# Borrowing score banks for start-up work, splitting the mask preparation, deferring part of the turn, and reordering the late steps and the tail of the attention and linear schedule

A Trainium2 kernel in Tile, reviewed for correctness before it was run.

## The reference

~~~python
import numpy as np
import jax
import jax.numpy as jnp
def _softmax(x, axis=-1):
    return jax.nn.softmax(x, axis=axis)
def _gelu(x):
    return jax.nn.gelu(x, approximate=True)
def _silu(x):
    return jax.nn.silu(x)
def _sigmoid(x):
    return jax.nn.sigmoid(x)
def _layernorm(x, axis=-1, eps=1e-05):
    m = jnp.mean(x, axis=axis, keepdims=True)
    v = jnp.var(x, axis=axis, keepdims=True)
    return (x - m) / jnp.sqrt(v + eps)
def _scatter_add(tgt, idx, src, axis=0):
    return tgt.at[idx].add(src)
def _segment_sum(src, seg, n):
    return jax.ops.segment_sum(src, seg, n)
kernel_name = 'mk_adaln_ffn_d1_seqx_r2_d1fd78'
def setup_inputs(seed: int=0):
    np.random.seed(seed)
    _w = jnp.asarray
    def _rec_inputs():
        import jax
        import jax.numpy as jnp
        _rk = jax.random.key(seed)
        x = 7.22e-05 + 1 * jax.random.normal(jax.random.fold_in(_rk, 1), (8, 512, 1024), jnp.float32)
        _lenS = 512 - jax.random.randint(jax.random.fold_in(_rk, 7), (8,), 0, max(1, 512 // 4) + 1, jnp.int32)
        _lenS2 = 512 - jax.random.randint(jax.random.fold_in(_rk, 8), (8,), 0, max(1, 512 // 4) + 1, jnp.int32)
        cond_2048 = jax.random.bernoulli(jax.random.fold_in(_rk, 11), 0.8975, (8, 1024)).astype(jnp.float32)
        return (x, cond_2048)
    x, cond_2048 = _rec_inputs()
    def _L0_cond_setup():
        import jax, jax.numpy as jnp
        import numpy as np
        import math
        D_MODEL = 512
        NUM_HEAD = 16
        NEG_INF = -1e+30
        key = jax.random.key(seed)
        k_x, k_m, k_q, k_k, k_v = jax.random.split(key, 5)
        B, C, T = (4, D_MODEL, 1024)
        x = jax.random.normal(k_x, (B, C, T), dtype=jnp.float32)
        mask = (jax.random.uniform(k_m, (B, T)) < 0.9).astype(jnp.float32)
        limit = math.sqrt(6.0 / (C + C))
        Wq = jax.random.uniform(k_q, (C, C), minval=-limit, maxval=limit, dtype=jnp.float32)
        Wk = jax.random.uniform(k_k, (C, C), minval=-limit, maxval=limit, dtype=jnp.float32)
        Wv = jax.random.uniform(k_v, (C, C), minval=-limit, maxval=limit, dtype=jnp.float32)
        b = jnp.zeros((1,), dtype=jnp.float32)
        return {'x': x, 'mask': mask, 'Wq': Wq, 'Wk': Wk, 'Wv': Wv, 'b': b}
    _L0_cond_all = _L0_cond_setup()
    _L0_cond_in = {k: v for k, v in _L0_cond_all.items() if k in ('Wq', 'Wk', 'Wv', 'b')}
    del _L0_cond_all
    def _L0_ffn_setup():
        import jax, jax.numpy as jnp
        import numpy as np
        EPS = 1e-07
        def per_token_quant_int8(x, eps=EPS):
            absmax = jnp.max(jnp.abs(x), axis=-1, keepdims=True)
            scale = jnp.maximum(absmax, eps) / 127.0
            q = jnp.clip(jnp.round(x / scale), -128, 127).astype(jnp.int8)
            return (q, scale)
        key = jax.random.key(seed)
        k1, k2, k3, k4 = jax.random.split(key, 4)
        B, S, IN, OUT = (4, 2048, 1024, 1024)
        x = jax.random.normal(k1, (B, S, IN), dtype=jnp.float32)
        weight = jax.random.randint(k2, (OUT, IN), -127, 128, dtype=jnp.int32).astype(jnp.int8)
        w_scale = jax.random.uniform(k3, (OUT, 1), dtype=jnp.float32) * 0.01 + 0.0001
        bias = jax.random.normal(k4, (OUT,), dtype=jnp.float32)
        return {'x': x, 'weight': weight, 'w_scale': w_scale, 'bias': bias}
    _L0_ffn_all = _L0_ffn_setup()
    _L0_ffn_in = {k: v for k, v in _L0_ffn_all.items() if k in ('weight', 'w_scale', 'bias')}
    del _L0_ffn_all
    return {'x': x, 'cond_2048': cond_2048, 'L0_cond_Wq': _L0_cond_in['Wq'], 'L0_cond_Wk': _L0_cond_in['Wk'], 'L0_cond_Wv': _L0_cond_in['Wv'], 'L0_cond_b': _L0_cond_in['b'], 'L0_ffn_weight': _L0_ffn_in['weight'], 'L0_ffn_w_scale': _L0_ffn_in['w_scale'], 'L0_ffn_bias': _L0_ffn_in['bias']}
def reference(x, cond_2048, L0_cond_Wq, L0_cond_Wk, L0_cond_Wv, L0_cond_b, L0_ffn_weight, L0_ffn_w_scale, L0_ffn_bias):
    import jax
    import jax.numpy as jnp
    def _L0_cond_ref(x, mask, Wq, Wk, Wv, b):
        import jax, jax.numpy as jnp
        import numpy as np
        import math
        D_MODEL = 512
        NUM_HEAD = 16
        NEG_INF = -1e+30
        B, C, T = x.shape
        H = NUM_HEAD
        Dh = C // H
        def proj(W):
            y = jnp.einsum('oc,bct->bto', W, x)
            return y.reshape(B, T, H, Dh).transpose(0, 2, 1, 3)
        Q, K, V = (proj(Wq), proj(Wk), proj(Wv))
        att = jnp.einsum('bhqd,bhkd->bhqk', Q, K) * (1.0 / math.sqrt(Dh))
        att = att + b[0]
        m = mask[:, None, None, :]
        att = att * m + (1.0 - m) * NEG_INF
        att = jax.nn.softmax(att, axis=-1)
        y = jnp.einsum('bhqk,bhkd->bhqd', att, V)
        y = y.transpose(0, 2, 1, 3).reshape(B, T, C)
        return y.transpose(0, 2, 1)
    def _L0_ffn_ref(x, weight, w_scale, bias):
        import jax, jax.numpy as jnp
        import numpy as np
        EPS = 1e-07
        def per_token_quant_int8(x, eps=EPS):
            absmax = jnp.max(jnp.abs(x), axis=-1, keepdims=True)
            scale = jnp.maximum(absmax, eps) / 127.0
            q = jnp.clip(jnp.round(x / scale), -128, 127).astype(jnp.int8)
            return (q, scale)
        q, in_scale = per_token_quant_int8(x)
        acc = jnp.einsum('bsk,nk->bsn', q, weight, preferred_element_type=jnp.int32)
        out = acc.astype(jnp.float32) * in_scale * w_scale[:, 0] + bias
        return out.astype(jnp.float16)
    x = x + _L0_ffn_ref(_L0_cond_ref(x, cond_2048, L0_cond_Wq, L0_cond_Wk, L0_cond_Wv, L0_cond_b), L0_ffn_weight, L0_ffn_w_scale, L0_ffn_bias)
    return x
_drawn_inputs = setup_inputs
def setup_inputs(seed=0):
    import zlib
    import numpy as np
    out = dict(_drawn_inputs(seed))
    spreads = {}
    factors = {}
    for name, (base, spread) in spreads.items():
        noise = np.random.default_rng([zlib.crc32(name.encode()), seed]).standard_normal(out[name].shape)
        drawn = base * np.exp(spread * noise) if base else spread * noise
        out[name] = jnp.asarray(drawn.astype(out[name].dtype))
    for name, factor in factors.items():
        out[name] = (out[name] * factor).astype(out[name].dtype)
    return out
~~~

## The kernel before

This version passed the check below.

~~~python
import math
from contextlib import ExitStack
import concourse.bass as bass
import concourse.tile as tile
from concourse import mybir
from concourse.masks import make_identity
from concourse._compat import with_exitstack
F32 = mybir.dt.float32
F16 = mybir.dt.float16
BF = mybir.dt.bfloat16
I8 = mybir.dt.int8
I32 = mybir.dt.int32
F32R = mybir.dt.float32r
AF = mybir.ActivationFunctionType
ALU = mybir.AluOpType
AX = mybir.AxisListType
PSUM = bass.MemoryType.PSUM
P = 128
DH = 32
HG = P // DH
HALF = 512
NEG = 1e30
HIGH = 3.0e38
ROUND = 12582912.0
EPS = 1e-7
@with_exitstack
def kernel_body(
    ctx: ExitStack,
    tc: tile.TileContext,
    x: bass.AP,
    cond: bass.AP,
    condT: bass.AP,
    wqT: bass.AP,
    wkT: bass.AP,
    wvT: bass.AP,
    att_b: bass.AP,
    w8T: bass.AP,
    w_scale: bass.AP,
    bias: bass.AP,
    out: bass.AP,
):
    nc = tc.nc
    B, C, T = x.shape
    N = out.shape[2]
    NG = C // P
    NT = T // P
    NH = T // HALF
    HN = HALF // P
    n_groups = B * NG
    n_halves = n_groups * NH
    n_steps = n_halves * NT
    SG = NH * NT
    UH = HG * HN
    SCALE = 1.0 / math.sqrt(DH)
    const = ctx.enter_context(tc.tile_pool(name="const", bufs=1))
    xpool = ctx.enter_context(tc.tile_pool(name="x", bufs=5))
    mpool = ctx.enter_context(tc.tile_pool(name="mask", bufs=2))
    qkpool = ctx.enter_context(tc.tile_pool(name="qk", bufs=2))
    stack = ctx.enter_context(tc.tile_pool(name="stack", bufs=4))
    epool = ctx.enter_context(tc.tile_pool(name="e", bufs=3))
    small = ctx.enter_context(tc.tile_pool(name="small", bufs=2))
    work = ctx.enter_context(tc.tile_pool(name="work", bufs=1))
    ps_s = ctx.enter_context(tc.tile_pool(name="ps_s", bufs=2, space=PSUM))
    ps_m = ctx.enter_context(tc.tile_pool(name="ps_m", bufs=1, space=PSUM))
    ps_av = ctx.enter_context(tc.tile_pool(name="ps_av", bufs=1, space=PSUM))
    ps_job = ctx.enter_context(tc.tile_pool(name="ps_job", bufs=1, space=PSUM))
    def bank(name, dtype=F32, shape=(P, HALF)):
        return ps_job.tile(list(shape), dtype, tag="job", name=name)
    x_sb = {}
    def load_x(b, c):
        x_sb[b, c] = xpool.tile([P, T], F32, tag="x", name=f"x_{b}_{c}")
        nc.sync.dma_start(x_sb[b, c], x[b, c * P : (c + 1) * P, :])
    w_qk = {}
    def load_w(i, which):
        cols = slice(i % NG * P, (i % NG + 1) * P)
        name, src = (("wq", wqT), ("wk", wkT))[which]
        w = const.tile([P, NG, P], F32, tag=name, name=f"{name}_{i}")
        nc.sync.dma_start(w, src[:, cols].rearrange("(c p) o -> p c o", p=P))
        w_qk[i, which] = w
    wv_sb = const.tile([P, NG, C], F32, tag="wv", name="wv")
    load_w(0, 0)
    load_x(0, 0)
    load_x(0, 1)
    nb = const.tile([P, 1], F32, tag="nb", name="nb")
    nc.sync.dma_start(nb, att_b[0].partition_broadcast(P))
    cT = const.tile([P, B, NT], F32, tag="cT", name="cT")
    nc.sync.dma_start(cT, condT)
    nc.vector.tensor_scalar(nb, nb, NEG, None, ALU.add)
    ident = const.tile([P, P], BF, tag="ident", name="ident")
    make_identity(nc, ident)
    ones_b = const.tile([P, P], BF, tag="ones_b", name="ones_b")
    nc.gpsimd.memset(ones_b, 1.0)
    ones_f = const.tile([P, DH], F32, tag="ones_f", name="ones_f")
    nc.gpsimd.memset(ones_f, 1.0)
    rounding = const.tile([P, 2], F32, tag="rounding", name="rounding")
    nc.gpsimd.memset(rounding[:, 0:1], ROUND)
    nc.gpsimd.memset(rounding[:, 1:2], -ROUND)
    parts = []
    for a in range(2):
        part = const.tile([P, HN, HG, DH], BF, tag=f"part{a}", name=f"part{a}")
        nc.gpsimd.memset(part, 0.0)
        parts.append(part)
    w8_sb = const.tile([P, NT, N], BF, tag="w8", name="w8_sb")
    ws_sb = const.tile([P, N], F32, tag="ws", name="ws_sb")
    bias_sb = const.tile([P, N], F32, tag="bias", name="bias_sb")
    def load_ffn():
        nc.sync.dma_start(ws_sb, w_scale[0].partition_broadcast(P))
        nc.sync.dma_start(bias_sb, bias[0].partition_broadcast(P))
        for k in range(NT):
            w8 = work.tile([P, N // 4], I32, tag=("o", "o16")[k % 2], name=f"w8raw_{k}")
            nc.sync.dma_start(w8, w8T[k * P : (k + 1) * P, :])
            nc.gpsimd.tensor_copy(w8_sb[:, k, :], w8.bitcast(I8))
    masks = {}
    def load_mask(b):
        raw = work.tile([P, T], F32, tag="xr", name=f"mask_{b}")
        nc.sync.dma_start(raw, cond[b].partition_broadcast(P))
        masks[b] = raw
    def prepare_mask(b):
        raw = masks[b]
        top = mpool.tile([P, 1], F32, tag="top", name=f"top_{b}")
        nc.vector.tensor_reduce(top, raw, AX.X, ALU.max)
        row = mpool.tile([P, T], BF, tag="row", name=f"row_{b}")
        nc.vector.tensor_scalar(row, raw, top, nb, ALU.subtract, ALU.mult)
        kbias = mpool.tile([P, NT], F32, tag="kbias", name=f"kbias_{b}")
        nc.vector.tensor_scalar(kbias, cT[:, b, :], top, nb, ALU.subtract, ALU.mult)
        masks[b] = row, top, kbias
    full = {}
    splits = {}
    def project(i, which, h, part):
        b, g = divmod(i, NG)
        name = "qk"[which]
        w = w_qk[i, which]
        cols = slice(h * HALF, (h + 1) * HALF)
        if part == 0:
            jobs[name] = bank(f"{name}ps_{i}_{h}")
        acc = jobs[name]
        for c in range(part * NG // 2, (part + 1) * NG // 2):
            nc.tensor.matmul(acc, w[:, c, :], x_sb[b, c][:, cols], start=(c == 0), stop=(c == NG - 1))
        if part == 0:
            return
        if h == 0:
            high = work.tile([P, T], F32R, tag=f"{name}h", name=f"{name}h_{i}")
            low = work.tile([P, T], F32R, tag=f"{name}l", name=f"{name}l_{i}")
            splits[i, which] = high, low
        high, low = splits[i, which]
        f = qkpool.tile([P, HALF], F32, tag=f"{name}{h}", name=f"{name}f_{i}_{h}")
        full[i, which, h] = f
        top = masks[b][1]
        for dst in (high[:, cols], f):
            if which == 0:
                nc.scalar.activation(dst, acc, AF.Copy, scale=top)
            else:
                nc.scalar.copy(dst, acc)
        def rest():
            if which == 0:
                nc.vector.scalar_tensor_tensor(
                    low[:, cols], acc, top, high[:, cols].bitcast(F32), ALU.mult, ALU.subtract
                )
            else:
                nc.vector.tensor_tensor(
                    low[:, cols], acc, high[:, cols].bitcast(F32), ALU.subtract
                )
        later.append(rest)
    v_sb = {}
    def project_v(i, h, part):
        b, g = divmod(i, NG)
        HK = NT // 2
        if part == 0:
            jobs["v"] = bank(f"vps_{i}_{h}", shape=(P, HK, P))
        if h == 0 and part == 0:
            v_sb[i] = work.tile([P, NT, P], F32, tag="v", name=f"v_{i}", bufs=2)
        acc = jobs["v"]
        for t in range(part * HK // 2, (part + 1) * HK // 2):
            k = h * HK + t
            for c in range(NG):
                nc.tensor.matmul(
                    acc[:, t, :],
                    x_sb[b, c][:, k * P : (k + 1) * P],
                    wv_sb[:, c, g * P : (g + 1) * P],
                    start=(c == 0),
                    stop=(c == NG - 1),
                )
        if part == 1:
            nc.scalar.copy(v_sb[i][:, h * HK : (h + 1) * HK, :], acc)
    stacks = {}
    def stack_head(i, j, which):
        order = ((0, 0, 1, 1), (0, 1, 0, 1))[which]
        high_low = splits[i, which]
        s = stack.tile([P, T], F32R, tag="qk"[which], name=f"{'qk'[which]}s_{i}_{j}")
        for a, part in enumerate(order):
            nc.sync.dma_start(
                s[a * DH : (a + 1) * DH, :].bitcast(F32),
                high_low[part][j * DH : (j + 1) * DH, :].bitcast(F32),
            )
        stacks[i, j, which] = s
    tops = {}
    def maxima(k):
        X, u = divmod(k, UH)
        i, h = divmod(X, NH)
        j, n = divmod(u, HN)
        q, kk = stacks[i, j, 0], stacks[i, j, 1]
        row = masks[i // NG][0]
        if u == 0:
            tops[X] = small.tile([P, HN, HG], F32, tag="tops", name=f"tops_{X}")
        acc = ps_m.tile([P, NH, HALF], F32, tag="m", name=f"mps_{k}")
        n0 = h * HN + n
        for a in range(NH):
            nc.tensor.matmul(
                acc[:, a, :],
                q[:, n0 * P : (n0 + 1) * P],
                kk[:, a * HALF : (a + 1) * HALF],
                start=True,
                stop=True,
            )
        rest = work.tile([P, T], BF, tag="rest", name=f"rest_{k}")
        nc.vector.tensor_tensor_reduce(
            out=rest,
            in0=acc.rearrange("p h t -> p (h t)"),
            in1=row,
            scale=-1.0,
            scalar=HIGH,
            op0=ALU.add,
            op1=ALU.min,
            accum_out=tops[X][:, n, j : j + 1],
        )
    shifts = {}
    def split_tops(X):
        left = tops.pop(X)
        part = parts[X % 2]
        for s in range(3):
            piece = part[:, :, :, s]
            nc.gpsimd.tensor_copy(piece, left)
            if s < 2:
                nc.gpsimd.tensor_tensor(left, left, piece, ALU.subtract)
    def place_tops(X):
        tr = bank(f"trps_{X}", BF, (P, HN, P))
        for n in range(HN):
            nc.tensor.transpose(tr[:, n, :], parts[X % 2][:, n].rearrange("p j r -> p (j r)"), ident)
        shifts[X] = small.tile([P, HN, P], BF, tag="shift", name=f"shift_{X}")
        nc.vector.tensor_copy(shifts[X], tr)
    exps = {}
    sums = {}
    def scores(s):
        X, kc = divmod(s, NT)
        i, h = divmod(X, NH)
        kbias = masks[i // NG][2]
        q = full[i, 0, h]
        kh, k0 = divmod(kc, HN)
        k = full[i, 1, kh]
        shift = shifts[X].rearrange("p n t -> p (n t)")
        accs = [ps_s.tile([P, 2, HALF], F32, tag="s", name=f"sps_{s}_{a}") for a in range(2)]
        for j in range(HG):
            r = slice(j * DH, (j + 1) * DH)
            nc.tensor.matmul(
                accs[j // 2][:, j % 2, :], ones_b[r, :], shift[r, :], start=True, stop=False
            )
        for j in range(HG):
            r = slice(j * DH, (j + 1) * DH)
            nc.tensor.matmul(
                accs[j // 2][:, j % 2, :],
                k[r, k0 * P : (k0 + 1) * P],
                q[r, :],
                start=False,
                stop=True,
            )
        e = epool.tile([P, HG, HALF], F32, tag="e", name=f"e_{s}")
        for a, acc in enumerate(accs):
            nc.scalar.activation(
                e[:, 2 * a : 2 * a + 2, :], acc, AF.Exp, bias=kbias[:, kc : kc + 1], scale=SCALE
            )
        exps[s] = e
    def add_up(s):
        X, kc = divmod(s, NT)
        if kc == 0:
            return
        if kc == 1:
            sums[X] = work.tile([P, HG, HALF], F32, tag="sum", name=f"sum_{X}", bufs=2)
        other = exps[s - 1] if kc == 1 else sums[X]
        pieces = HG if s % SG in (9, 15) else 1
        for a in range(pieces):
            js = slice(a * HG // pieces, (a + 1) * HG // pieces)
            nc.gpsimd.tensor_tensor(sums[X][:, js, :], other[:, js, :], exps[s][:, js, :], ALU.add)
    accs_av = {}
    ys = {}
    def product(s):
        X, kc = divmod(s, NT)
        i, h = divmod(X, NH)
        if kc == 0:
            accs_av[X] = ps_av.tile([P, HALF], F32, tag="av", name=f"av_{X}")
        for j in range(HG):
            r = slice(j * DH, (j + 1) * DH)
            nc.tensor.matmul(
                accs_av[X][r, :],
                v_sb[i][:, kc, r],
                exps[s][:, j, :],
                start=(kc == 0),
                stop=(kc == NT - 1),
            )
        if kc == NT - 1:
            if h == 0:
                ys[i] = work.tile([P, T], F32, tag="y", name=f"y_{i}", bufs=2)
            nc.scalar.copy(ys[i][:, h * HALF : (h + 1) * HALF], accs_av.pop(X))
    dens = {}
    def denominators(X):
        acc = bank(f"dps_{X}")
        for j in range(HG):
            nc.tensor.matmul(
                acc[j * DH : (j + 1) * DH, :], ones_f, sums[X][:, j, :], start=True, stop=True
            )
        del sums[X]
        dens[X] = work.tile([P, HALF], F32, tag="den", name=f"den_{X}")
        nc.vector.tensor_copy(dens[X], acc)
    def normalise(X, step):
        i, h = divmod(X, NH)
        d = dens[X]
        if step < HN:
            piece = d[:, step * P : (step + 1) * P]
            nc.vector.reciprocal(piece, piece)
        else:
            y = ys[i][:, h * HALF : (h + 1) * HALF]
            nc.vector.tensor_tensor(y, y, d, ALU.mult)
    quants = {}
    def quantise(i, step):
        y = ys[i]
        if step == 0:
            scale = small.tile([P, 1], F32, tag="scale", name=f"scale_{i}")
            nc.vector.tensor_reduce(scale, y, AX.X, ALU.max, apply_absolute_value=True)
            nc.vector.tensor_scalar(scale, scale, EPS, 1.0 / 127.0, ALU.max, ALU.mult)
            inv = small.tile([P, 1], F32, tag="inv", name=f"inv_{i}")
            nc.vector.reciprocal(inv, scale)
            quants[i] = inv, scale
        elif step == 1:
            nc.scalar.activation(y, y, AF.Identity, bias=rounding[:, 0:1], scale=quants[i][0])
        else:
            qt = work.tile([P, T], BF, tag="qt", name=f"qt_{i}")
            nc.scalar.activation(qt, y, AF.Identity, bias=rounding[:, 1:2])
            del ys[i]
            quants[i] = qt, quants[i][1]
    outs = {}
    def turn(i):
        qt, scale = quants.pop(i)
        tr = bank(f"qtps_{i}", BF, (P, NT, P))
        for k in range(NT):
            nc.tensor.transpose(tr[:, k, :], qt[:, k * P : (k + 1) * P], ident)
        qT = work.tile([P, NT, P], BF, tag="qT", name=f"qT_{i}")
        nc.vector.tensor_scalar(qT, tr, -128.0, 127.0, ALU.max, ALU.min)
        outs[i] = qT, scale
    def linear(i, h):
        b, g = divmod(i, NG)
        if h == 0:
            xr = work.tile([P, T], F32, tag="xr", name=f"xr_{i}")
            nc.sync.dma_start(xr, x[b, g * P : (g + 1) * P, :])
            o = work.tile([P, N], F32, tag="o", name=f"o_{i}")
            o16 = work.tile([P, N], F16, tag="o16", name=f"o16_{i}")
            outs[i] += xr, o, o16
        qT, scale, xr, o, o16 = outs[i]
        cols = slice(h * HALF, (h + 1) * HALF)
        acc = bank(f"fps_{i}_{h}")
        for k in range(NT):
            nc.tensor.matmul(acc, qT[:, k, :], w8_sb[:, k, cols], start=(k == 0), stop=(k == NT - 1))
        def rest():
            nc.vector.scalar_tensor_tensor(
                o[:, cols], acc, scale, ws_sb[:, cols], ALU.mult, ALU.mult
            )
        def finish():
            nc.gpsimd.tensor_tensor(o16[:, cols], o[:, cols], bias_sb[:, cols], ALU.add)
            nc.gpsimd.tensor_tensor(o[:, cols], o16[:, cols], xr[:, cols], ALU.add)
            if h == NH - 1:
                nc.sync.dma_start(out[b, g * P : (g + 1) * P, :], o)
                del outs[i]
        later.append(rest)
        next_step.append(finish)
    ctx.enter_context(
        tc.manual_schedule(
            engines={
                mybir.EngineType.PE,
                mybir.EngineType.DVE,
                mybir.EngineType.Activation,
                mybir.EngineType.Pool,
            }
        )
    )
    jobs = {}
    later = []
    next_step = []
    def flush(items):
        while items:
            items.pop(0)()
    LEAD = 1
    Q0 = 13 - 2 * SG
    def group(i):
        return 0 <= i < n_groups
    def half(X):
        return 0 <= X < n_halves
    def before_units(i, slot):
        if slot == 6 and group(i - 1):
            denominators(2 * i - 1)
        if slot == 12 and group(i):
            denominators(2 * i)
        if slot in (7, 15):
            X = 2 * i + (1 if slot == 7 else 2)
            if half(X):
                place_tops(X)
    def between_units(i, slot):
        if slot in (13, 14) and group(i + 2):
            project(i + 2, 0, 0, slot - 13)
        if slot in (0, 1) and group(i + 1):
            project(i + 1, 0, 1, slot)
        if 2 <= slot < 6 and group(i + 1):
            h, part = divmod(slot - 2, 2)
            project(i + 1, 1, h, part)
        if 8 <= slot < 12 and group(i + 1):
            h, part = divmod(slot - 8, 2)
            project_v(i + 1, h, part)
        if slot == 15 and group(i - 1):
            turn(i - 1)
        if slot in (6, 12) and group(i - 2):
            linear(i - 2, slot // 12)
    def after_units(i, slot):
        if 6 <= slot <= 10 and group(i - 1):
            normalise(2 * i - 1, slot - 6)
        if slot >= 12 and group(i):
            normalise(2 * i, slot - 12)
        if slot == 0 and group(i - 1):
            normalise(2 * i - 2, 4)
        if 11 <= slot <= 13 and group(i - 1):
            quantise(i - 1, slot - 11)
        if group(i + 1):
            b, g = divmod(i + 1, NG)
            if slot in (1, 2, 4, 6):
                stack_head(i + 1, (slot + 1) // 2 if slot > 1 else 0, 0)
            if slot in (5, 6):
                stack_head(i + 1, slot - 5, 1)
                if slot == 6:
                    stack_head(i + 1, 2, 1)
                    stack_head(i + 1, 3, 1)
            if slot in (2, 6) and group(i + 2):
                load_w(i + 2, slot // 6)
            if g == NG - 2 and slot == 13 and b + 1 < B:
                load_mask(b + 1)
            if g == NG - 1 and b + 1 < B:
                if slot == 1:
                    prepare_mask(b + 1)
                if slot == 7:
                    load_x(b + 1, 0)
                if slot == 11:
                    for c in range(1, NG):
                        load_x(b + 1, c)
    load_mask(0)
    load_x(0, 2)
    load_x(0, 3)
    load_w(0, 1)
    prepare_mask(0)
    for s in range(Q0, n_steps):
        i, slot = divmod(s, SG)
        if s >= 0:
            scores(s)
        if s >= 1:
            product(s - 1)
        late = s % NT == NT - 1
        if late and half((s + 1) // NT):
            split_tops((s + 1) // NT)
        flush(next_step)
        if late and s >= 1:
            add_up(s - 1)
        if s >= 0 and s % NT != NT - 2:
            add_up(s)
        before_units(i, slot)
        k = 2 * (s + NT + LEAD)
        if 0 <= k < n_halves * UH:
            maxima(k)
        between_units(i, slot)
        if 0 <= k < n_halves * UH:
            maxima(k + 1)
        flush(later)
        after_units(i, slot)
        if s == 8 - SG:
            load_ffn()
        if s == 3 - SG:
            nc.sync.dma_start(wv_sb, wvT.rearrange("(c p) o -> p c o", p=P))
    last = n_groups - 1
    product(n_steps - 1)
    normalise(2 * last, 4)
    denominators(2 * last + 1)
    for h in range(NH):
        linear(last - 1, h)
        flush(later)
        flush(next_step)
    for step in range(5):
        normalise(2 * last + 1, step)
    for step in range(3):
        quantise(last, step)
    turn(last)
    for h in range(NH):
        linear(last, h)
        flush(later)
        flush(next_step)
def kernel(
    x,
    cond_2048,
    L0_cond_Wq,
    L0_cond_Wk,
    L0_cond_Wv,
    L0_cond_b,
    L0_ffn_weight,
    L0_ffn_w_scale,
    L0_ffn_bias,
):
    import numpy as np
    import concourse.bacc as bacc
    from concourse.bass_utils import run_bass_kernel_spmd as run
    x = np.asarray(x)
    cond = np.asarray(cond_2048)
    B, C, T = x.shape
    n_out = np.asarray(L0_ffn_weight).shape[0]
    ins = {
        "x": x,
        "cond": cond,
        "condT": cond.reshape(B, T // P, P).transpose(2, 0, 1),
        "wqT": np.asarray(L0_cond_Wq).T,
        "wkT": np.asarray(L0_cond_Wk).T,
        "wvT": np.asarray(L0_cond_Wv).T,
        "att_b": np.asarray(L0_cond_b).reshape(1, 1),
        "w8T": np.ascontiguousarray(np.asarray(L0_ffn_weight).T).view(np.int32),
        "w_scale": np.asarray(L0_ffn_w_scale).reshape(1, n_out),
        "bias": np.asarray(L0_ffn_bias).reshape(1, n_out),
    }
    nc = bacc.Bacc("TRN2", target_bir_lowering=False, num_devices=1)
    arrays, args = {}, []
    for name, a in ins.items():
        a = np.ascontiguousarray(a)
        arrays[f"in_{name}"] = a
        args.append(
            nc.dram_tensor(
                f"in_{name}", a.shape, mybir.dt.from_np(a.dtype), kind="ExternalInput"
            ).ap()
        )
    args.append(nc.dram_tensor("out_0", (B, C, n_out), F32, kind="ExternalOutput").ap())
    with tile.TileContext(nc) as tc:
        kernel_body(tc, *args)
    r = run(nc, [arrays], core_ids=[0])
    return r.results[0]["out_0"]
~~~

## The change

The change shortens start-up and drain of a hand-scheduled attention and int8 linear pipeline. Before step 0 the score banks are idle, so projection jobs and most maxima units borrow them. Mask preparation moves the wide pass that fills `row` to the Scalar engine, as two activations, and is split over three steps, and late steps issue one maxima unit earlier. At the end, the last two exponentials go straight into the denominator matmuls instead of through the Pool sum, and the tail interleaves the remaining denominators, linear and quantise work.

~~~diff
--- before.py
+++ after.py
@@ -50,8 +50,9 @@
     n_halves = n_groups * NH
     n_steps = n_halves * NT
     SG = NH * NT
     UH = HG * HN
+    NOT_SUMMED = 2
     SCALE = 1.0 / math.sqrt(DH)
     const = ctx.enter_context(tc.tile_pool(name="const", bufs=1))
     xpool = ctx.enter_context(tc.tile_pool(name="x", bufs=5))
     mpool = ctx.enter_context(tc.tile_pool(name="mask", bufs=2))
@@ -63,9 +64,12 @@
     ps_s = ctx.enter_context(tc.tile_pool(name="ps_s", bufs=2, space=PSUM))
     ps_m = ctx.enter_context(tc.tile_pool(name="ps_m", bufs=1, space=PSUM))
     ps_av = ctx.enter_context(tc.tile_pool(name="ps_av", bufs=1, space=PSUM))
     ps_job = ctx.enter_context(tc.tile_pool(name="ps_job", bufs=1, space=PSUM))
+    early = [True]
     def bank(name, dtype=F32, shape=(P, HALF)):
+        if early[0]:
+            return ps_s.tile(list(shape), dtype, tag="s", name=name)
         return ps_job.tile(list(shape), dtype, tag="job", name=name)
     x_sb = {}
     def load_x(b, c):
         x_sb[b, c] = xpool.tile([P, T], F32, tag="x", name=f"x_{b}_{c}")
@@ -114,17 +118,25 @@
     def load_mask(b):
         raw = work.tile([P, T], F32, tag="xr", name=f"mask_{b}")
         nc.sync.dma_start(raw, cond[b].partition_broadcast(P))
         masks[b] = raw
-    def prepare_mask(b):
-        raw = masks[b]
-        top = mpool.tile([P, 1], F32, tag="top", name=f"top_{b}")
-        nc.vector.tensor_reduce(top, raw, AX.X, ALU.max)
-        row = mpool.tile([P, T], BF, tag="row", name=f"row_{b}")
-        nc.vector.tensor_scalar(row, raw, top, nb, ALU.subtract, ALU.mult)
-        kbias = mpool.tile([P, NT], F32, tag="kbias", name=f"kbias_{b}")
-        nc.vector.tensor_scalar(kbias, cT[:, b, :], top, nb, ALU.subtract, ALU.mult)
-        masks[b] = row, top, kbias
+    def prepare_mask(b, step):
+        if step == 0:
+            raw = masks[b]
+            top = mpool.tile([P, 1], F32, tag="top", name=f"top_{b}")
+            nc.vector.tensor_reduce(top, raw, AX.X, ALU.max)
+            less = mpool.tile([P, 1], F32, tag="less", name=f"less_{b}")
+            nc.vector.tensor_scalar(less, top, -1.0, None, ALU.mult)
+            kbias = mpool.tile([P, NT], F32, tag="kbias", name=f"kbias_{b}")
+            nc.vector.tensor_scalar(kbias, cT[:, b, :], top, nb, ALU.subtract, ALU.mult)
+            row = mpool.tile([P, T], BF, tag="row", name=f"row_{b}")
+            masks[b] = row, top, kbias, raw, less
+        elif step == 1:
+            _, _, _, raw, less = masks[b]
+            nc.scalar.activation(raw, raw, AF.Identity, bias=less)
+        else:
+            row, _, _, raw, _ = masks[b]
+            nc.scalar.activation(row, raw, AF.Copy, scale=nb)
     full = {}
     splits = {}
     def project(i, which, h, part):
         b, g = divmod(i, NG)
@@ -201,9 +213,10 @@
         q, kk = stacks[i, j, 0], stacks[i, j, 1]
         row = masks[i // NG][0]
         if u == 0:
             tops[X] = small.tile([P, HN, HG], F32, tag="tops", name=f"tops_{X}")
-        acc = ps_m.tile([P, NH, HALF], F32, tag="m", name=f"mps_{k}")
+        pool, tag = (ps_s, "s") if early[0] and k % 3 else (ps_m, "m")
+        acc = pool.tile([P, NH, HALF], F32, tag=tag, name=f"mps_{k}")
         n0 = h * HN + n
         for a in range(NH):
             nc.tensor.matmul(
                 acc[:, a, :],
@@ -270,14 +283,14 @@
             )
         exps[s] = e
     def add_up(s):
         X, kc = divmod(s, NT)
-        if kc == 0:
+        if kc == 0 or s >= n_steps - NOT_SUMMED:
             return
         if kc == 1:
             sums[X] = work.tile([P, HG, HALF], F32, tag="sum", name=f"sum_{X}", bufs=2)
         other = exps[s - 1] if kc == 1 else sums[X]
-        pieces = HG if s % SG in (9, 15) else 1
+        pieces = HG if s % SG in (10, 15) else 1
         for a in range(pieces):
             js = slice(a * HG // pieces, (a + 1) * HG // pieces)
             nc.gpsimd.tensor_tensor(sums[X][:, js, :], other[:, js, :], exps[s][:, js, :], ALU.add)
     accs_av = {}
@@ -302,13 +315,20 @@
             nc.scalar.copy(ys[i][:, h * HALF : (h + 1) * HALF], accs_av.pop(X))
     dens = {}
     def denominators(X):
         acc = bank(f"dps_{X}")
-        for j in range(HG):
-            nc.tensor.matmul(
-                acc[j * DH : (j + 1) * DH, :], ones_f, sums[X][:, j, :], start=True, stop=True
-            )
-        del sums[X]
+        terms = [sums.pop(X)]
+        if X == n_halves - 1:
+            terms += [exps[s] for s in range(n_steps - NOT_SUMMED, n_steps)]
+        for a, term in enumerate(terms):
+            for j in range(HG):
+                nc.tensor.matmul(
+                    acc[j * DH : (j + 1) * DH, :],
+                    ones_f,
+                    term[:, j, :],
+                    start=(a == 0),
+                    stop=(a == len(terms) - 1),
+                )
         dens[X] = work.tile([P, HALF], F32, tag="den", name=f"den_{X}")
         nc.vector.tensor_copy(dens[X], acc)
     def normalise(X, step):
         i, h = divmod(X, NH)
@@ -342,9 +362,11 @@
         tr = bank(f"qtps_{i}", BF, (P, NT, P))
         for k in range(NT):
             nc.tensor.transpose(tr[:, k, :], qt[:, k * P : (k + 1) * P], ident)
         qT = work.tile([P, NT, P], BF, tag="qT", name=f"qT_{i}")
-        nc.vector.tensor_scalar(qT, tr, -128.0, 127.0, ALU.max, ALU.min)
+        later.append(
+            lambda: nc.vector.tensor_scalar(qT, tr, -128.0, 127.0, ALU.max, ALU.min)
+        )
         outs[i] = qT, scale
     def linear(i, h):
         b, g = divmod(i, NG)
         if h == 0:
@@ -438,10 +460,10 @@
                 load_w(i + 2, slot // 6)
             if g == NG - 2 and slot == 13 and b + 1 < B:
                 load_mask(b + 1)
             if g == NG - 1 and b + 1 < B:
-                if slot == 1:
-                    prepare_mask(b + 1)
+                if slot < 3:
+                    prepare_mask(b + 1, slot)
                 if slot == 7:
                     load_x(b + 1, 0)
                 if slot == 11:
                     for c in range(1, NG):
@@ -449,29 +471,35 @@
     load_mask(0)
     load_x(0, 2)
     load_x(0, 3)
     load_w(0, 1)
-    prepare_mask(0)
+    for step in range(3):
+        prepare_mask(0, step)
     for s in range(Q0, n_steps):
         i, slot = divmod(s, SG)
+        if s == 0:
+            early[0] = False
         if s >= 0:
             scores(s)
+        k = 2 * (s + NT + LEAD)
+        units = 0 <= k < n_halves * UH
+        late = s % NT == NT - 1
+        if late and units:
+            maxima(k)
         if s >= 1:
             product(s - 1)
-        late = s % NT == NT - 1
         if late and half((s + 1) // NT):
             split_tops((s + 1) // NT)
         flush(next_step)
         if late and s >= 1:
             add_up(s - 1)
         if s >= 0 and s % NT != NT - 2:
             add_up(s)
         before_units(i, slot)
-        k = 2 * (s + NT + LEAD)
-        if 0 <= k < n_halves * UH:
+        if units and not late:
             maxima(k)
         between_units(i, slot)
-        if 0 <= k < n_halves * UH:
+        if units:
             maxima(k + 1)
         flush(later)
         after_units(i, slot)
         if s == 8 - SG:
@@ -479,19 +507,22 @@
         if s == 3 - SG:
             nc.sync.dma_start(wv_sb, wvT.rearrange("(c p) o -> p c o", p=P))
     last = n_groups - 1
     product(n_steps - 1)
+    denominators(2 * last + 1)
     normalise(2 * last, 4)
-    denominators(2 * last + 1)
-    for h in range(NH):
-        linear(last - 1, h)
-        flush(later)
-        flush(next_step)
     for step in range(5):
         normalise(2 * last + 1, step)
-    for step in range(3):
+    linear(last - 1, 0)
+    quantise(last, 0)
+    flush(later)
+    linear(last - 1, 1)
+    for step in range(1, 3):
         quantise(last, step)
+    flush(later)
+    flush(next_step)
     turn(last)
+    flush(later)
     for h in range(NH):
         linear(last, h)
         flush(later)
         flush(next_step)
~~~

## The check

The check is the build for the chip, then a run in the instruction-level simulator with its race detector on. The run must end, and the outputs must be finite and agree with the reference within bounds. The ways it can end:

A. it passes
B. a data race: two accesses to the same memory (SBUF, PSUM or DRAM) that nothing orders, a PSUM bank conflict among them
C. a semaphore race: a wait that different increments can meet, or an increment or clear that is not ordered with a wait and can change what the wait sees
D. deadlock or hang: instructions wait on each other for ever, whether the build finds the cycle, the simulator stops, or the run times out
E. NaN or inf turns up in an output or on the way
F. wrong values: finite, but they differ from the reference by more than the check allows
G. a read of memory that was never written or still holds another tile's data, or an access out of bounds
H. the build refuses the kernel: no space, an operand or instruction that the hardware rules do not allow, or a check of the builder such as low-precision accumulation
I. the chip stops the program with an error

## The review, before the run

Constants: NG=4, NT=8, NH=2, HN=4, SG=16, n_halves=64, n_steps=512, Q0=-19. `manual_schedule` covers PE, DVE, Activation and Pool, so each of these should keep program order. A slot wait there is safe if the old tile's last access comes earlier in that order, and not safe if that access is queued behind the waiter on the same engine.

**Early PSUM.** `ps_s` has two 2-bank slots; all pools together fill 8 banks.
- Before s=0, one job tile (q, k or v) spans two steps while maxima units pass through the other slot.
- The tightest case is s=-6/-5. The v job takes one slot, then `maxima(7)` and `maxima(8)` follow one another in the other, and the v part-1 matmuls come last. The free pool serves this, because the DVE read for unit 7 is ordered earlier.
- s=-3/-2 is the same, with units 13 and 14 around `project(1,0,0,·)`.
- Two jobs are never open together. `place_tops(0)` at s=-1 follows the release of q_1_0.

**Mask.**
- `raw` shares tag `xr` with one slot. `load_mask` comes after the slot-13 `flush(next_step)`, which reads the old `xr`. The last read of `raw` is at slot 2, and the next `xr` comes at slot 6. Safe.
- `row`, `kbias`, `top` and `less` have two slots, and the previous occupants are long dead.
- `row` is written at slot 2 of group 4b+2 and first read at slot 7 of group 4b+3.
- (raw - top)*nb is the same arithmetic as before, and 0/1 differences are exact.

**Late maxima.** At a late step k = 16X+16, so `tops[X+1]` opens before `split_tops(X)` reads `tops[X]`. Two slots suffice, and all 16 units of X are already issued.

**Turn.** The lambda captures the locals `qT` and `tr`. It is flushed in the same step, before another job bank is asked for. `linear(i-2,1)` at slot 12 has already read the old qT.

**Denominator terms.**
- `add_up` skips 510 and 511, and `denominators(63)` adds `exps[510]` and `exps[511]`. Each term is counted once.
- `e` has three slots and nothing is allocated after 511.
- Four interleaved accumulation groups share one bank, each in its own 32-partition quadrant. The Trainium skill's page "PSUM — Partial Sum Buffer" calls such groups independent, and `product` already does this.

**SBUF.** The total is about 208,000 bytes of about 212,800. `less` adds almost nothing.

**Tail, the least trusted place.** The tail is now:

`product(n_steps - 1)`, `denominators(2 * last + 1)`, `normalise(2 * last, 4)`.

Before the change, `normalise` came first.
- `dens[X] = work.tile([P, HALF], F32, tag="den", ...)` lives in `work`, which has `bufs=1`, and the call gives no override. There is one den slot.
- In group 31, `denominators(62)` runs at slot 12 and `normalise(62, 0..3)` at slots 12 to 15. Step 4, `nc.vector.tensor_tensor(y, y, d, ALU.mult)`, would fall at slot 0 of group 32, which does not exist. Only the tail issues it, and it reads `dens[62]`.
- `denominators(63)` now comes first. Its `nc.vector.tensor_copy(dens[X], acc)` is the first write of den_63 and needs the only slot.
- That slot is free only after every access to den_62, including the multiply of `normalise(62, 4)`.
- Both instructions are on DVE, which is in manual order. The copy waits for the release, and the release waits for a multiply queued behind the copy.
- Inside the loop the order is right: step 4 of an even half at slot 0 precedes `denominators` at slot 6, and slot 10 precedes slot 12. Only the tail inverts it.

If DVE work could still be reordered, the multiply could go first and the kernel would pass. The `manual_schedule` over DVE argues against that. The build should report the slot deadlock.

The rest of the tail is orderly. Each `linear` bank is drained by `flush(later)` before the next job bank, `quantise(last, 0)` follows all of `normalise(63, ·)`, and `flush(next_step)` finishes group 30 before `turn(last)`.

Chances: A 10%, B 1%, C 1%, D 81%, E 1%, F 2%, G 2%, H 2%, I 0%.

Forecast: D.

## The result

The version deadlocked.

~~~text
DeadlockException: Deadlock detected!
Tile xr_31_21967 (needed by I-21968, InstDMACopy from kernel.py::374) is waiting for a slot of tag 'xr' of pool 'work' (bufs=1); all of that tag's slots are held by xr_30_21919.
Tile fps_30_0_21923 (needed by I-21924, InstMatmult from kernel.py::382) is waiting for a slot of tag 'job' of pool 'ps_job' (bufs=1); all of that tag's slots are held by dps_63_21898.
Tile den_63_21911 (needed by I-21912, InstTensorCopy from kernel.py::332) is waiting for a slot of tag 'den' of pool 'work' (bufs=1); all of that tag's slots are held by den_62_21808.
If the tiles on a line above must be live at the same time, raise bufs= for their tag or give some of them another tag.
  line 570, in kernel: with tile.TileContext(nc) as tc:
~~~

## The repair

A later version passed the same check. Against the failing version:

~~~diff
--- before.py
+++ after.py
@@ -65,9 +65,9 @@
     ps_m = ctx.enter_context(tc.tile_pool(name="ps_m", bufs=1, space=PSUM))
     ps_av = ctx.enter_context(tc.tile_pool(name="ps_av", bufs=1, space=PSUM))
     ps_job = ctx.enter_context(tc.tile_pool(name="ps_job", bufs=1, space=PSUM))
-    early = [True]
+    early = ["projections"]
     def bank(name, dtype=F32, shape=(P, HALF)):
-        if early[0]:
+        if early[0] == "projections":
             return ps_s.tile(list(shape), dtype, tag="s", name=name)
         return ps_job.tile(list(shape), dtype, tag="job", name=name)
     x_sb = {}
@@ -476,8 +476,10 @@
         prepare_mask(0, step)
     for s in range(Q0, n_steps):
         i, slot = divmod(s, SG)
+        if s == -NT - LEAD:
+            early[0] = "maxima"
         if s == 0:
-            early[0] = False
+            early[0] = None
         if s >= 0:
             scores(s)
         k = 2 * (s + NT + LEAD)
@@ -508,8 +510,8 @@
             nc.sync.dma_start(wv_sb, wvT.rearrange("(c p) o -> p c o", p=P))
     last = n_groups - 1
     product(n_steps - 1)
+    normalise(2 * last, 4)
     denominators(2 * last + 1)
-    normalise(2 * last, 4)
     for step in range(5):
         normalise(2 * last + 1, step)
     linear(last - 1, 0)
~~~

## Which parts matter

Each of these was run through the same check:

- only the part of the repair at lines 68 to 70 (from `early = [True]`) of the failing version: deadlocked, as before
- only the part of the repair at lines 479 to 480 (from `if s == 0:`) of the failing version: deadlocked, as before
- only the part of the repair at lines 511 to 512 (from `denominators(2 * last + 1)`) of the failing version: passed the check

## Why

The tail now calls, in order:

`product(n_steps - 1)`
`denominators(2 * last + 1)`
`normalise(2 * last, 4)`

With 32 groups, `last` is 31, so these are `denominators(63)` and `normalise(62, 4)`.

Both use the tag `den`. `denominators` allocates `dens[X] = work.tile([P, HALF], F32, tag="den", ...)`, and `work` is opened with `bufs=1`. So den_62 and den_63 share one slot. den_63 may take it at its first write, the `nc.vector.tensor_copy(dens[X], acc)`, and only after every access to den_62 is done.

Group 31 issues `denominators(62)` at slot 12 and steps 0 to 3 of `normalise(62, ·)` at slots 12 to 15. In the loop, step 4 of an even half belongs to slot 0 of the next group, through `if slot == 0 and group(i - 1)`. Group 32 does not exist, so the tail issues that step. It is the last reader of den_62: `nc.vector.tensor_tensor(y, y, d, ALU.mult)`.

In code order the holder's last access, the multiply on den_62, stands after the waiter, the copy into den_63. Both are on the Vector engine, which is listed in `manual_schedule`. The copy waits for the slot, the slot waits for the multiply, and the multiply stands behind the copy in the same stream. That is the message's den line: den_63 waits, den_62 holds.

The other two lines of the message follow from this one.
- dps_63 holds the only `job` slot because the blocked copy is its reader. fps_30_0, from `linear(last - 1, 0)`, cannot get a bank.
- xr_31, from `linear(last, 0)`, waits for xr_30. The readers of xr_30 are the `finish` steps of group 30, which need the results of the blocked linear.

The repair that counts moves `normalise(2 * last, 4)` back above `denominators(2 * last + 1)`. The run with only that part passed. It is a cure: the multiply reads den_62 first, the slot is then free, and the copy fills it. The denominators still come before the remaining linear jobs, since only one multiply is placed ahead.

The rest of the repair changes `early` from a flag to three phases, so that job banks leave the score pool nine steps before step 0. Each of its two parts, run alone, deadlocked as before. It plays no part in this fault, and the passing run did without it. The runs do not say what that change is for.

A second `den` buffer would also break the cycle by this reasoning, at 2 KiB more per partition. That is not run, and whether it fits was not tested.

## On a chip

The build finds the deadlock, so no program reaches a chip. By the code, the objection is not idle: if the copy did go into the single slot in the written order, it would overwrite den_62 before the multiply of the first half used it, and the values would be wrong; this was not run.

## The review in hindsight

The review was right in letter and cause. The deciding step was to ask where step 4 of `normalise(62, ·)` is issued: "Step 4 ... would fall at slot 0 of group 32, which does not exist. Only the tail issues it". With the slot count of one and both instructions on the Vector engine, the inversion followed, and the message names the same tiles, den_63 and den_62.

Its reading of the early score-bank borrowing as safe stands as far as this check goes, since the failing version passed with that borrowing unchanged and only the tail order repaired.

It did not follow the block outward to the `job` and `xr` slots. That changes nothing in the verdict, but it would have foretold the other two lines of the message.

## What to carry to other kernels

When calls are reordered in a hand-scheduled kernel, list for each tag with one buffer the last access of the old tile and the first write of the new one, and check that the old access still comes first in code, above all where both are on one engine. Look hardest at the tail, where steps the loop would have issued in a trip that does not exist are written out by hand. In a deadlock message with several waits, look for the line whose holder is released only by an instruction placed behind the waiter; the others may be no more than its consequences.
